# A change to a kernel

A Trainium2 kernel in Tile. Each change is traced through the code before it is run; then its result is given, and at the end why.

## The inputs

The reference program's inputs, by name, type and shape:

~~~text
x: float32 [1, 4096, 512]
ctx_1024: float32 [1, 3202, 512]
itok_BxS2_4_31999: int32 [1, 3202]
ctxb_2048x64: float32 [1, 3202, 64]
L0_xattn_A: float32 [64, 64]
L0_xattn_Bmat: float32 [512, 64]
L0_xattn_Cmat: float32 [64, 512]
L0_xattn_W_in: float32 [512, 512]
L0_xattn_b_in: float32 [512]
L0_xattn_W_qkv: float32 [1536, 512]
L0_xattn_b_qkv: float32 [1536]
L0_xattn_W_o: float32 [512, 512]
L0_xattn_b_o: float32 [512]
L0_xattn_W_prog: float32 [512, 64]
L0_xattn_b_prog: float32 [512]
L0_xattn_g1: float32 [512]
L0_xattn_beta1: float32 [512]
L0_xattn_g2: float32 [512]
L0_xattn_beta2: float32 [512]
~~~

## The kernel

This version passes the check below. Parts that the changes do not touch are left out, as marked.

~~~python
import heapq
from contextlib import ExitStack
from functools import partial
import concourse.bass as bass
import concourse.tile as tile
from concourse import mybir
from concourse.masks import make_identity
from concourse._compat import with_exitstack
F32 = mybir.dt.float32
BF16 = mybir.dt.bfloat16
I32 = mybir.dt.int32
AF = mybir.ActivationFunctionType
# ... lines 13 to 16 left out
T, S2, H, NH, HD, NS = 4096, 3202, 512, 8, 64, 64
P = 128
NC = H // P
NCH = 26
CK = 128
NDC = NCH // 2
REST = S2 - (NCH - 1) * CK
GC = 4
QB = 512
NQB = T // QB
NT = QB // P
QU = QB // 2
LAG = 4
EPS = 1e-5
L = 16
LT = 4
# ... lines 33 to 38 stand in the diff
QSTEP, RSTEP = 12 * STEP, 12 * STEP
def keys(c):
    return CK if c < NCH - 1 else REST
def blocks(c):
# ... lines 43 to 48 stand in the diff
    KEEP, ALONE = 6000, 30000
    SHIFT = {}
    def __init__(self, rings, held):
        self.rings = rings
        self.taken = {r: list(held.get(r, ())) for r in rings}
        self.pieces, self.givers = {}, {}
    def add(self, name, engine, cost, run, after=(), due=0, take=(), give=(), kind=None):
        assert name not in self.pieces, name
        sort = name if isinstance(name, str) else name[0]
        if sort in ("row", "query", "rows", "queries"):
            sort += "." + name[-1]
        due += self.SHIFT.get(sort, 0)
        self.pieces[name] = dict(
            name=name, engine=engine, cost=cost, run=run, after=after, due=due, take=take,
            give=give, kind=kind, at=len(self.pieces),
        )
        for g in give:
            self.givers[g] = self.givers.get(g, 0) + 1
    def order(self):
# ... lines 68 to 77 left out
        free = dict.fromkeys(self.LATE, 0)
        last, now, events, out = None, 0, [], []
# ... lines 80 to 86 left out
        while len(out) < len(pieces):
            for e in self.LATE:
                if free[e] > now:
# ... lines 90 to 106 left out
                if e == "PE":
                    if p["kind"] != last:
                        cost += self.LEAVE if p["kind"] else self.ENTER
                    last = p["kind"]
# ... lines 111 to 119 left out
            now = events[0][0]
            while events and events[0][0] <= now:
                _, late, _, p = heapq.heappop(events)
# ... lines 123 to 155 left out
):
    nc = tc.nc
    dram = ctx.enter_context(tc.tile_pool(name="dram", bufs=1, space=DRAM))
    x1d = dram.tile([T, H], F32, name="x1d")
    kd = dram.tile([NC, NDC, P, 2 * CK], F32, name="kd")
    vd = dram.tile([NC, NDC, CK, 2, P], F32, name="vd")
    const = ctx.enter_context(tc.tile_pool(name="const", bufs=1))
    u = const.tile([P, L, NCK], F32, name="u")
    END = NCK - QU // L
    nc.gpsimd.memset(u[NS:, :, END:], 0.0)
    ident = const.tile([P, P], F32, name="ident")
    make_identity(nc, ident)
    ones = const.tile([P, HD], F32, name="ones")
    nc.vector.memset(ones, 1.0)
    twice = const.tile([P, HD], F32, name="twice")
    nc.vector.tensor_tensor(twice, ident[:, :HD], ident[:, HD:], ALU.add)
    shifts = const.tile([P, NQB * NC], F32, name="shifts")
    kx = const.tile([P, NC, HD], F32, name="kx")
    vx = const.tile([P, H], F32, name="vx")
    nc.gpsimd.memset(vx, 0.0)
    neg_half = const.tile([P, 1], F32, name="neg_half")
    nc.gpsimd.memset(neg_half, -0.5)
    g1s = const.tile([P, NC], F32, name="g1s")
    be1s = const.tile([P, NC], F32, name="be1s")
    g2s = const.tile([P, NC], F32, name="g2s")
    be2s = const.tile([P, NC], F32, name="be2s")
    bqkv = const.tile([P, 3 * NC], F32, name="bqkv")
    wc = const.tile([P, NC, NS], F32, name="wc")
    bu = const.tile([P, 1], F32, name="bu")
# ... lines 185 to 191 stand in the diff
    kv = actx.enter_context(tc.tile_pool(name="kv", bufs=1))
    wq = kv.tile([P, NC, H], F32, name="wq")
    wo = kv.tile([P, NC, H], F32, name="wo")
    ln = actx.enter_context(tc.tile_pool(name="ln", bufs=2))
    def stats(xt, n, name, pool=None):
        pool = pool or ln
        st = pool.tile([P, nc.vector.BN_STATS_DIM], F32, tag="st", name=f"st_{name}")
# ... lines 199 to 202 left out
    def factors(mv, n, name, pool=None):
# ... lines 204 to 209 left out
        nc.gpsimd.tensor_scalar(
            nmr[:n], mv[:n, 0:1], rstd[:n], -1.0, ALU.mult, ALU.mult
        )
        return rstd, nmr
    def scaled(xt, fs, n, name, pool=None):
        rstd, nmr = fs
        xh = (pool or ln).tile([P, H], F32, tag="xh", name=f"xh_{name}")
        nc.scalar.activation(
            xh[:n], xt[:n], AF.Identity, bias=nmr[:n], scale=rstd[:n]
        )
        return xh
    def normalize(xt, n, name, later=False, pool=None):
        fs = factors(stats(xt, n, name, pool), n, name, pool)
        last = partial(scaled, xt, fs, n, name, pool)
        return last if later else last()
    def transposes(pool, tag, xh, n, name):
        name = f"tp_{name}"
        tp = pool.tile([P, NC, P], F32, tag=tag, name=name) if pool else m_tile([P, NC, P], name)
        for c in range(NC):
            nc.tensor.transpose(
                tp[:, c, :n], xh[:n, c * P : (c + 1) * P], ident[:n, :n]
            )
        return tp[:, :, :n]
    xp_ = actx.enter_context(tc.tile_pool(name="xp", bufs=2))
    xnp = actx.enter_context(tc.tile_pool(name="xnp", bufs=2))
# ... lines 235 to 241 left out
    qt = {}
# ... lines 243 to 248 left out
        for half in range(2):
# ... lines 250 to 262 left out
        qt[Q, hp] = t
    first_xns = []
    def first_queries(x0):
        xns = []
        for half in range(2):
            xn = xnp.tile([P, NC, QU], F32, tag="xn", name=f"xn_0_{half}")
            xns.append(xn)
            for t in range(NT // 2):
                name = f"x{half * QU + t * P}"
                last = normalize(x0[:, half * (NT // 2) + t, :], P, name, later=True)
                yield
                yield
                xh = last()
# ... lines 276 to 284 left out
        for _ in pieces:
# ... lines 286 to 289 left out
    m_pools.append(prep.enter_context(tc.tile_pool(name="ps_p", bufs=1, space=PSUM)))
    wp = prep.enter_context(tc.tile_pool(name="wkv", bufs=1))
    cin = prep.enter_context(tc.tile_pool(name="cin", bufs=3))
# ... lines 293 to 298 left out
    def fetch_w(k, queue, part=slice(0, NC)):
# ... lines 300 to 328 left out
    def side():
# ... lines 330 to 393 left out
        sums = wp.tile([P, NS], F32, name="sums")
# ... lines 395 to 408 left out
        for dst, left, right in (
            (modb, mean, wp_t),
            (rowb, ones[:, 0:1], weighted(wo, bias[:, 2 * NC :], "rowv")),
        ):
# ... lines 413 to 428 left out
    def turn_chunk(c):
        if c < NCH:
# ... lines 431 to 434 left out
            copy = nc.vector.tensor_copy if c % 2 else nc.scalar.copy
            copy(cts[g][:, :, o : o + n], transposes(kps, "t", xhs.pop(c), n, f"c{c}"))
    with tc.manual_schedule():
# ... lines 438 to 456 left out
        for c in range(NCH):
# ... lines 458 to 462 left out
            parts = 1 if c < NCH - 1 else 2
# ... lines 464 to 486 left out
            if c < GC:
                if c == 1:
                    gain(1, wk)
                for _ in range((0, 1, 1, 1)[c]):
# ... lines 491 to 493 left out
            if c % GC < GC - 1 and c < NCH - 1:
                continue
            n_g = o + n
            for hp in range(NC):
                pk = kps.tile([P, 512], F32, tag="k", name=f"pk_{g}_{hp}")
# ... lines 499 to 506 left out
                ks = cin.tile([P, GC * CK], F32, tag="ks", name=f"ks_{g}_{hp}")
                nc.scalar.activation(
                    ks[:, :n_g], pk[:, :n_g], AF.Identity, bias=bias[:, NC + hp : NC + hp + 1]
                )
                for b in range(g * GC, c + 1, 2):
                    m, k = blocks(b // 2) * CK, key0(b) - key0(g * GC)
                    nc.sync.dma_start(kd[hp, b // 2, :, :m], ks[:, k : k + m])
                if g == 0:
                    nc.gpsimd.tensor_copy(kx[:, hp, REST:], ks[:, : HD - REST])
                elif c == NCH - 1:
                    nc.gpsimd.tensor_copy(kx[:, hp, :REST], ks[:, CK : CK + REST])
                for _ in range(2 if g > 1 else 1):
                    next(work, None)
        left = sum(1 for _ in work)
        assert left == 0, left
    prep.close()
    lctx = ctx.enter_context(ExitStack())
    ps_s = lctx.enter_context(tc.tile_pool(name="ps_s", bufs=2, space=PSUM))
    ps_n = lctx.enter_context(tc.tile_pool(name="ps_n", bufs=1, space=PSUM))
    m_pools[:] = [ps_m, ps_n]
    ps_o = lctx.enter_context(tc.tile_pool(name="ps_o", bufs=1, space=PSUM))
# ... lines 528 to 546 stand in the diff
                        skip_group_check=True,
                    )
        w["ps"][c] = s
    def sample(w):
        Q, hp, half = w["at"]
        s = w["sample"] = ps_s.tile([P, 2, 2, QU], F32, tag="s", name=f"sm_{w['name']}")
        q = qt[Q, hp].rearrange("p (h t j) -> p t h j", h=2, t=2)
        for t in range(2):
            for a in range(2):
                r = slice(a * HD, (a + 1) * HD)
                nc.tensor.matmul(
                    s[t * HD : (t + 1) * HD, a, 0, :],
# ... lines 559 to 567 left out
    def spread(w):
        for part in range(2):
            for a in range(2):
                r = slice(a * HD, (a + 1) * HD)
                nc.tensor.matmul(
                    w["sample"][part * HD : (part + 1) * HD, a, 1, :HD],
                    w["m"][r].to_broadcast([HD, HD]),
# ... lines 575 to 579 left out
    def base(w):
        nc.vector.tensor_reduce(
            w["shift"], w["sample"][:, :, 1, :HD], AX.XY, ALU.max, negate=True
        )
    def extra(w):
        t = extras[w["at"][:2]] = accp.tile([P, 2, 2, P], F32, tag="extra", name=f"x_{w['name']}", bufs=4)
        nc.scalar.activation(
# ... lines 587 to 602 stand in the diff
        engine.tensor_tensor(
            w["acc"][:, :, :nb, :], t[:, :, :nb, :], before[:, :, :nb, :], ALU.add
        )
    def fold(w):
        acc = w["acc"]
# ... lines 608 to 641 stand in the diff
        else:
            w["pd"] = [m_tile([P, 512], f"pd_{w['name']}_{k}") for k in range(2)]
# ... lines 644 to 703 stand in the diff
            for k, n in (("st", nc.vector.BN_STATS_DIM), ("mv", nc.vector.BN_AGGR_DIM), ("rstd", 1), ("nm", 1)):
                v[k] = ln.tile([P, n], F32, tag=f"{k}_2", name=f"{k}_{name}")
            nc.vector.bn_stats(v["st"], get())
            nc.vector.bn_aggr(v["mv"], v["st"])
        def factors_(v):
            nc.gpsimd.tensor_scalar(v["rstd"], v["mv"][:, 1:2], EPS, None, ALU.add)
            nc.gpsimd.tensor_tensor(v["rstd"], v["rstd"], neg_half, ALU.pow)
            nc.gpsimd.tensor_scalar(v["nm"], v["mv"][:, 0:1], v["rstd"], -1.0, ALU.mult, ALU.mult)
        def scaled_(v, get, t):
            if t == 0:
                for w, name in zip(vs, names):
                    w["xh"] = ln.tile([P, H], F32, tag="xh", name=f"xh_{name}")
            nc.scalar.activation(v["xh"], get(), AF.Identity, bias=v["nm"], scale=v["rstd"])
        for t, (k, v) in enumerate(zip(ks, vs)):
            plan.add((*k, "stats"), "DVE", 870, partial(stats_, v, gets[t], names[t]), [after[t]],
                     d + t, ["fs"])
            plan.add((*k, "factors"), "POOL", 1050, partial(factors_, v), [(*k, "stats")], d + 2000)
            plan.add((*k, "scaled"), "ACT", 800, partial(scaled_, v, gets[t], t),
                     [(*k, "factors")] + ([(*ks[0], "scaled")] if t else []), d + 3 * STEP + t,
                     [] if t else ["xh", "xh"], [("fs", (*k, "stats")), gives[t]])
        return vs
    def queries(plan, Q, d):
        xns, copied = [], []
        for half in range(2):
            ks = [("query", Q, half * 2 + t) for t in range(2)]
            at = [Q * QB + half * QU + t * P for t in range(2)]
            k2, vs, w = ("queries", Q, half), [{}, {}], {}
            def load(v, r):
                v["x"] = xp_.tile([P, H], F32, tag="x", name=f"x_{r}", bufs=4)
                nc.sync.dma_start(v["x"], x[r : r + P, :])
            for t in range(2):
                plan.add((*ks[t], "load"), "SP", 60, partial(load, vs[t], at[t]), [from_(d - 2 * STEP)],
                         d - 2 * STEP, ["x"])
            nv = norm_pieces(plan, ks, [lambda v=v: v["x"] for v in vs], d, [(*k, "load") for k in ks],
                             [f"x{r}" for r in at], [("x", (*k, "load")) for k in ks])
            def turn(half=half, nv=nv, at=at, w=w):
                xn = xnp.tile([P, NC, QU], F32, tag="xn", name=f"xn_{Q}_{half}")
                xns.append(xn)
                w["turns"] = [turned(xn, nv[t]["xh"], t, f"x{at[t]}") for t in range(2)]
                for one in w["turns"]:
                    next(one)
            plan.add((*k2, "turn"), "PE", 1050, turn, [(*k, "scaled") for k in ks], d + 4 * STEP,
                     ["m", "m", "xn"], [("xh", (*ks[0], "scaled"))])
            for t in range(2):
                plan.add((*ks[t], "copy"), "ACT", 560, lambda t=t, w=w: next(w["turns"][t], None),
                         [(*k2, "turn")], d + 5 * STEP + t, [], [("m", (*k2, "turn"))])
                copied.append((*ks[t], "copy"))
            d += 2 * QSTEP
        head_pieces(plan, Q, range(NC), xns, copied, d, QSTEP // 2,
                    [("xn", ("queries", Q, half, "turn")) for half in range(2)])
    def head_pieces(plan, Q, hps, xns, copied, d, apart, xn_):
        for hp in hps:
# ... lines 756 to 759 left out
            plan.add(("heads", Q, hp), "PE", 3700, head, copied, d, ["m", "q"], xn_)
# ... lines 761 to 763 left out
    def project(plan, Q, halves, d, index):
        for half in halves:
            ks = [("row", Q, half * 2 + t) for t in range(2)]
            at = [Q * QB + half * QU + t * P for t in range(2)]
            k2, vs, w = ("rows", Q, half), [{}, {}], {}
            now = plan.ALONE if Q == NQB - 1 else 0
            def load(v, r):
                v["x"] = xp_.tile([P, H], F32, tag="x", name=f"xr_{r}", bufs=4)
                nc.sync.dma_start(v["x"], x[r : r + P, :])
            def row(v):
                nc.gpsimd.tensor_tensor(v["x"], v["x"], rowb, ALU.add)
            def outs(half=half, vs=vs, at=at):
                for t, v in enumerate(vs):
                    v["pa"] = m_tile([P, H], f"pa_{at[t]}")
                    for c in range(NC):
                        nc.tensor.matmul(
                            v["pa"],
                            o_t[Q, c, half][:, t * P : (t + 1) * P],
                            wo[:, c, :],
                            start=(c == 0),
                            stop=(c == NC - 1),
                        )
            def x1_(v, r):
                v["x1"] = xp_.tile([P, H], F32, tag="x1", name=f"x1_{r}")
                nc.vector.tensor_tensor(v["x1"], v["pa"], v["x"], ALU.add)
            def mod(v):
# ... lines 790 to 803 stand in the diff
            nv = norm_pieces(plan, ks, [lambda v=v: v["x1"] for v in vs], d + STEP, [(*k, "x1") for k in ks],
                             [f"y{r}" for r in at], [("x1", (*k2, "outs"))] * 2)
            for t in range(2):
                plan.add((*ks[t], "mod"), "POOL", 1280, partial(mod, vs[t]), [(*ks[t], "x1")], d + 2 * STEP,
                         [], [("x1", (*k2, "outs"))])
                plan.add((*ks[t], "store"), "SP", 60, partial(store, vs[t], at[t]), [(*ks[t], "mod")],
                         d + 3 * STEP, [], [("x", (*ks[t], "load"))])
            def turn(vs=vs, nv=nv, at=at):
                for t, v in enumerate(vs):
                    v["tp"] = transposes(None, "m", nv[t]["xh"], P, f"y{at[t]}")
            def copy(t, vs=vs, w=w, at=at):
                if t == 0:
                    w["xn"] = xp_.tile([P, 2, NC, P], F32, tag="xn2", name=f"xn2_{at[0]}", bufs=1)
                nc.scalar.copy(w["xn"][:, t], vs[t]["tp"])
            def inputs(w=w, at=at):
                w["pu"] = m_tile([P, P], f"pu_{at[0]}")
                for c in range(NC):
                    for t in range(2):
                        nc.tensor.matmul(
                            w["pu"][t * NS : (t + 1) * NS], wc[:, c, :], w["xn"][:, t, c, :],
                            start=(c == 0), stop=(c == NC - 1), skip_group_check=True,
                        )
            def kept(t, w=w, at=at):
                to, c0 = divmod(at[t] // L, NCK)
                hs, of = slice(to * NS, (to + 1) * NS), slice(t * NS, (t + 1) * NS)
                nc.scalar.activation(
# ... lines 830 to 833 left out
                    scale=2.0,
                )
            plan.add((*k2, "turn"), "PE", 1050, turn, [(*k, "scaled") for k in ks], d + 5 * STEP - now,
                     ["m", "m", "xn2"], [("xh", (*ks[0], "scaled"))])
            for t in range(2):
                plan.add((*ks[t], "copy"), "ACT", 560, partial(copy, t),
                         [(*k2, "turn")] + ([(*ks[0], "copy")] if t else []), d + 6 * STEP + t, [],
                         [("m", (*k2, "turn"))])
            plan.add((*k2, "inputs"), "PE", 700, inputs, [(*k, "copy") for k in ks], d + 7 * STEP - now,
                     ["m"], [("xn2", (*k2, "turn"))])
            for t in range(2):
                plan.add((*ks[t], "kept"), "ACT", 280, partial(kept, t), [(*k2, "inputs")],
                         d + 8 * STEP + t, [], [("m", (*k2, "inputs"))])
            d += 2 * RSTEP
# ... lines 848 to 870 stand in the diff
    outr = out.rearrange("(v c j) o -> v j c o", v=2, j=L)
    counts = (NCK, END)
    sv, rows, xl = {}, {}, []
    LAST = T - QU
    def fetch(j):
        if j not in rows:
            rows[j] = sp_.tile([P, 2, H], F32, tag="s", name=f"row_{j}")
        for v, n in enumerate(counts):
            nc.sync.dma_start(rows[j][:n, v, :], x1r[v, j, :n])
    def last_fetch():
        for g in range(2):
            r = LAST + g * P
            t = xp_.tile([P, H], F32, tag="x", name=f"xr_{r}", bufs=4)
            nc.sync.dma_start(t, x[r : r + P, :])
            xl.append(t)
    def open_scan():
        t = qp.tile([P, QB], F32, tag="q", name="c2")
# ... lines 888 to 890 left out
        one = xnp.tile([P, 8, NCK], F32, tag="xn", name="scan_1")
# ... lines 892 to 895 left out
        two = xnp.tile([P, 1024], F32, tag="xn", name="scan_2")
        at_ = 0
# ... lines 898 to 901 left out
        ):
            sv[name] = two[:, at_ : at_ + n]
            at_ += n
        assert at_ <= 1024
    def on_a(z, right, **how):
        for v in range(2):
            r = slice(v * NS, (v + 1) * NS)
            nc.tensor.matmul(z[r], a_t[r, r], right[r], stop=True, skip_group_check=True, **how)
# ... lines 910 to 916 left out
    def sweep(k, start, end, d=0, pace=0, after=()):
        def bank(q):
            return sv["za" if k == "a" else "z"][q % 2]
        def at_(j):
# ... lines 921 to 962 left out
    def products(j, s, part=slice(0, H)):
        for g in range(2):
            for v in range(2):
                r, to = slice(v * NS, (v + 1) * NS), slice(g * HD, (g + 1) * HD)
# ... lines 967 to 970 left out
    def outputs(j):
        n = counts[1]
        spread = j % 3 < 2
        def row(v):
# ... lines 975 to 1006 left out
        nc.vector.tensor_reduce(bad, ok, AX.X, ALU.add, negate=True)
# ... lines 1008 to 1029 left out
    def last_rows(plan, d):
        n = len(units) - 1
        v = dict(x1={}, xh={}, tp={}, pu={}, fs={})
        def wide():
            t = sp_.tile([P, 2, H], F32, tag="s", name="xn_l")
            v["xn"] = [t[:, g, :].rearrange("p (c k) -> p c k", c=NC) for g in range(2)]
            sv["y"] = sp_.tile([P, 2, H], F32, tag="s", name="y_l")
        def x1_(g):
            if g == 0:
                wide()
            v["x1"][g] = xp_.tile([P, H], F32, tag="x1", name=f"x1_l{g}")
            nc.vector.tensor_tensor(v["x1"][g], sv["yb"][g], xl[g], ALU.add)
# ... lines 1042 to 1051 left out
                    nc.tensor.transpose(tp[:, c, :], v["xh"][g][:, c * P : (c + 1) * P], ident)
# ... lines 1053 to 1071 left out
            nc.gpsimd.tensor_tensor(xl[g], v["x1"][g], modb, ALU.add)
# ... lines 1073 to 1095 left out
        for g in range(2):
            plan.add(("last", NC - 1, g), "PE", 950, partial(last_products, NC - 1, [g]),
                     [("scale", n, g), ("last", NC - 2)], d + g)
            plan.add(("l.x1", g), "DVE", 690, partial(x1_, g), [("last", NC - 1, g), "rows"] + ([("l.x1", 0)] if g else []), d + g,
                     ["x1"] + ([] if g else ["p", "p"]))
            plan.add(("l.stats", g), "DVE", 870, partial(stats_, g), [("l.x1", g)], d + g)
            plan.add(("l.factors", g), "POOL", 1100, partial(factors_, g), [("l.stats", g)], d + g)
            plan.add(("l.scaled", g), "ACT", 800, partial(scaled_, g), [("l.factors", g)], d + g)
            mt = [] if g else ["mt"]
            plan.add(("l.turn", g), "PE", 570, partial(turn_, g), [("l.scaled", g), "close"], d + g, mt)
            plan.add(("l.copy", g), "ACT", 590, partial(copy_, g), [("l.turn", g)], d + g, [],
                     [] if g else [("mt", ("l.turn", g))])
            plan.add(("l.inputs", g), "PE", 1050, partial(inputs_, g), [("l.copy", g)], d + g, mt)
            plan.add(("l.kept", g), "DVE", 350 if g else 500, partial(kept_, g), [("l.inputs", g)],
                     d + g, [], [] if g else [("mt", ("l.inputs", g))])
            plan.add(("l.mod", g), "POOL", 1250, partial(mod_, g), [("l.x1", g), ("l.factors", 1)],
                     d + 6 * STEP)
            plan.add(("l.store", g), "SP", 350, partial(store_, g), [("l.mod", g)], d + 6 * STEP)
        plan.add("l.terms", "PE", 1100, terms_, [("l.kept", g) for g in range(2)], d, ["mt"], [], "quarters")
        for t in range(PRE + LT):
            if t:
                plan.add(("l.z", t), "PE", 150, partial(on_, t), [("l.h", t - 1)], d, [], [], "quarters")
            plan.add(("l.tanh", t), "ACT", 180, partial(tanh_, t), [("l.z", t) if t else "l.terms"], d)
            plan.add(("l.h", t), "DVE", 180, partial(h_, t), [("l.tanh", t)], d)
        plan.add("l.from", "DVE", 180, from_, [("l.h", PRE)], d + 7 * STEP)
        plan.add("l.states", "DVE", 290, states_, [("l.h", PRE + LT - 1)], d, [], [("mt", "l.terms")])
    def last_ys(name):
        sl = sv["sl"]
        for g in range(2):
            hs = slice(g * NS, (g + 1) * NS)
# ... lines 1126 to 1128 left out
    def last_output(g):
        nc.vector.scalar_tensor_tensor(
            xl[g], sv["pyl", g], 0.5, xl[g], ALU.mult, ALU.add
        )
        queue = nc.scalar if g else nc.sync
        queue.dma_start(out[LAST + g * P : LAST + (g + 1) * P, :], xl[g])
    def neighbours():
        sl = sv["sl"]
        nc.vector.tensor_copy(sl[:NS, 0:1], sv["end0"][NS:, END : END + 1])
# ... lines 1138 to 1151 stand in the diff
        w["shift"] = shifts[:, Q * NC + hp : Q * NC + hp + 1]
        q = [("q", Q, hp)] if Q or hp else []
        first = i if half == 0 else index[Q, hp, 0]
        if half == 0:
            d = max(s0 - REF, 0) * STEP
            plan.add(("sample", i), "PE", 440, partial(sample, w), q, d, ["s"],
                     [("q", ("heads", Q, hp))], "quarters")
            plan.add(("maximum", i), "DVE", 680, partial(maximum, w), [("sample", i)], d + 1000,
                     ["max"])
            plan.add(("spread", i), "PE", 130, partial(spread, w), [("maximum", i)], d + 1000, [],
                     [("max", ("maximum", i))], "quarters")
# ... lines 1163 to 1173 stand in the diff
                     [("scores", i, c), ("base", first)], d + 1000, ["p"],
                     [("s", ("scores", i, c))])
# ... lines 1176 to 1184 stand in the diff
                dve = w["last"] or c not in POOL_SUMS
                before = {1: ("weights", i, 0), 2: ("rest", i)}.get(c, ("add", i, c - 1))
                plan.add(("add", i, c), "DVE" if dve else "POOL", (100 + 1200 * part) if dve else 2382,
                         partial(add, w, c, nc.vector if dve else nc.gpsimd),
                         [("weights", i, c), before], d + 1200,
                         ["acc"] if c == 1 else [],
                         [p] + ([("p", ("weights", i, 0))] if c == 1 else []))
            if c == 1:
                plan.add(("rest", i), "DVE", 700, partial(rest, w), [("add", i, 1), ("extra", first)],
                         d + 1300, [], [("extra", ("extra", first))])
        d += 2000
        finish(w, i, d - 40 * STEP if w["last"] else d, plan)
        return d
    def drain(plan):
        n = len(units) - 1
        d = len(steps) * STEP
        stored = [("row", NQB - 1, t, "store") for t in range(NT // 2)]
        plan.add("fetch", "SP", 500, last_fetch, stored + [("weights", n, NDC - 1)], d, ["x", "x"])
# ... lines 1203 to 1205 left out
        plan.add("rows", "POOL", 2560, rows_, ["fetch"], d + 4 * STEP)
        kept_ = [("row", NQB - 1, t, "kept") for t in range(NT // 2)]
        a0 = d + (LAG + 2 - 6 * NDC) * STEP + 4000
        plan.add("c2", "SP", 200, open_scan, [("heads", NQB - 1, NC - 1)], a0 - 6 * STEP, ["xn", "xn", "q"])
        plan.add("open", "DVE", 600, first_scan, ["c2", ("whole", n - 4), *kept_], a0, ["m", "m"])
        for p in sweep("a", None, "end1", a0 + 1000, A_PACE, ["open"]):
            plan.add(*p)
        plan.add("start", "SP", 0, ready_scan, ["fetch", ("sums", n)], d - 2 * STEP, ["s"])
        plan.add("yb", "SP", 0, ready_rows, [("whole", n - 1)], a0, ["m", "m"])
        plan.add("py1", "SP", 0, ready_py, ["start", ("whole", n)], d, ["s"])
        for c in range(NC - 1):
            i = units.index((NQB - 1, c, 1))
            plan.add(("last", c), "PE", 1900, partial(last_products, c),
                     ["yb", ("scale", i, 0)] + ([("last", c - 1)] if c else []), d + 8 * STEP + c)
        for j in range(L):
            plan.add(("fetch", j), "SP", 100, partial(fetch, j),
                     ["fetch", ("product", n, j // 2)], d + (5 + j / 2) * STEP, ["p"])
# ... lines 1223 to 1229 left out
            sv["py"][0] = [ps_n.tile([P, H], F32, tag="m", name="py_n"), two[:, 0, :]]
# ... lines 1231 to 1252 left out
        for name, new, old, count, bad, of in (
            ("b", lambda: sv["end0"][:, 1:], lambda: sv["end1"][:, 1:], NCK, "bad", [("b", "end")]),
            ("l", lambda: sv["sl"][:, : P : LT], lambda: sv["st"], P // LT, "badl",
             ["l.near", "l.from", ("differ", "b", 2)]),
        ):
# ... lines 1258 to 1280 left out
    def attend():
        flat = [rows[j].rearrange("p v h -> p (v h)") for j in range(L)]
        banks = [b for pair in sv["py"][::-1] for b in pair]
        po = sv["pyl"]
        xt, xh = (rows[13][:, v, :] for v in range(2))
        xn, q4 = (rows[14][:, v, :].rearrange("p (c k) -> p c k", c=NC) for v in range(2))
# ... lines 1287 to 1294 left out
        tops, top, dens, den = few(NDC + 1), few(1), few(NDC + 1), few(1)
        def wide(c):
            return REST if c == NDC else blocks(c) * CK
# ... lines 1298 to 1315 left out
        with tc.For_i(0, T, P) as r:
# ... lines 1317 to 1329 left out
            for hp in range(NC):
# ... lines 1331 to 1333 left out
                for a in range(2):
                    h = slice(a * HD, (a + 1) * HD)
                    for c in range(NDC + 1):
                        ps = banks[c % 2][:, : wide(c)]
# ... lines 1338 to 1349 left out
                    for c in range(NDC + 1):
                        nc.vector.tensor_scalar(s(c), s(c), den, None, ALU.mult)
                        n = min(wide(c), CK)
                        nb = wide(c) // n
# ... lines 1354 to 1357 left out
                        nc.scalar.copy(
                            pt[:n, :nb], banks[2][:n, : nb * P].rearrange("p (b k) -> p b k", b=nb)
                        )
                        for b in range(nb):
                            vb = v(c)[:, b, h] if c < NDC else vx[:, hp * P + a * HD :][:, :HD]
                            nc.tensor.matmul(
                                po[h, :P], vb[:n], pt[:n, b, :],
                                start=(c == 0 and b == 0), stop=(c == NDC),
                            )
                    nc.scalar.copy(o4[h, hp, :], po[h, :P])
# ... lines 1368 to 1374 left out
            for c in range(NC):
                nc.tensor.matmul(
                    banks[1][:NS, :P], wc[:, c, :], xn[:, c, :], start=(c == 0), stop=(c == NC - 1)
                )
            nc.scalar.activation(us, banks[1][:NS, :P], AF.Identity, bias=bu2[:NS], scale=2.0)
            nc.sync.dma_start(ud[:, bass.ds(r, P)], us)
        for half in range(2):
            hs = slice(half * NS, (half + 1) * NS)
            for part in range(2):
                a = (2 * half + part) * 1024
                n = min(1024, LAST - a)
                c0 = part * 1024 // L
                nc.sync.dma_start(flat[part][hs, :n], ud[:, a : a + n])
                nc.vector.tensor_copy(
                    u[hs, :, c0 : c0 + n // L].rearrange("s j c -> s c j"),
                    flat[part][hs, :n].rearrange("s (c j) -> s c j", j=L),
                )
            a = LAST + half * P - PRE - 1
            nc.sync.dma_start(sv["ul"][hs], ud[:, a : a + PRE + 1 + P])
        for k in ("end0", "sl"):
# ... lines 1395 to 1407 stand in the diff
        head_pieces(plan, 0, range(1, NC), first_xns, [], 4 * STEP, 4 * STEP,
                    [("xn", ("first", half)) for half in range(2)])
        index = {at_: i for i, at_ in enumerate(units)}
# ... lines 1411 to 1421 stand in the diff
            piece()
        pbad = m_tile([P, H], "pbad")
        for i, t in enumerate((sv["bad"], sv["badl"], sv["badr"])):
            nc.tensor.matmul(
                pbad[0:1, 0:1], t, ones[:, 0:1], start=(i == 0), stop=(i == 2)
            )
        nbad = small.tile([1, 1], I32, tag="nbad", name="nbad")
        nc.vector.tensor_copy(nbad, pbad[0:1, 0:1])
    n = nc.values_load(nbad[0:1, 0:1], min_val=0, max_val=P * (NCK + P // LT + 3 * len(units)))
    with tc.If(n > 0):
# ... lines 1432 to 1445 left out
        with tc.For_i(0, 2 * P // LT, 1):
            sl, th, h = sv["sl"], sv["thl"], sv["hw"][:, : P // LT]
            for j in range(LT):
                z = sv["z"][j // 4][:, j % 4, : P // LT]
                nc.tensor.matmul(z, a_t, sl[:, j : j + P - LT + 1 : LT], start=True, stop=True)
                nc.scalar.activation(th, z, AF.Tanh, scale=0.5)
                nc.vector.scalar_tensor_tensor(h, th, 1.0, z, ALU.add, ALU.mult)
# ... lines 1453 to 1509 left out
~~~

## The check

Each version is built for the chip and then run in the instruction-level simulator with its race detector on. The run must end, and the outputs must be finite and agree with the reference within bounds. A version can fail by a data race, a semaphore race, a deadlock, NaN or inf, wrong values, a read of memory that it has not written, or a refusal by the build. The simulator fills memory that was never written with NaN and refuses most reads of bytes that still belong to an earlier tile. Tile gives a tile its slot at its first write; tiles of one tag take their slots in the order in which the code first writes them, while other ready work may be reordered; a deadlock over slots is found when the kernel is built.

## Change 1, to the kernel above

~~~diff
--- before.py
+++ after.py
@@ -33,6 +33,7 @@
 PRE = 16
 NCK = T // L // 2
 NP = 18
+NKV, AHEAD_K, AHEAD_V = 10, 6, 4
 TOL = 2.0**-21
 RISE = 2.0**60
 STEP = 2150
@@ -43,6 +44,14 @@
     return 2 if c < NDC - 1 else 1
 def key0(c):
     return c * CK
+def wide(Q):
+    return Q < NQB - 1
+def chunks(Q, c):
+    if wide(Q):
+        return c // 2, (c % 2,)
+    return c, range(blocks(c))
+def last_step(Q, c):
+    return min(2 * c + 1, NCH - 2) if wide(Q) else c
 class Plan:
     LATE = {"PE": 110, "DVE": 130, "ACT": 110, "POOL": 100, "SP": 3000}
     ENTER, LEAVE = 110, 147
@@ -185,7 +194,7 @@
     bu2 = const.tile([P, 1], F32, name="bu2")
     rowb = const.tile([P, H], F32, name="rowb")
     modb = const.tile([P, H], F32, name="modb")
-    rises = const.tile([P, 6 * NC * NQB], F32, name="rises")
+    rises = const.tile([P, 3 * NC * (NQB + 1)], F32, name="rises")
     a_t = const.tile([P, P], F32, name="a_t")
     nc.vector.memset(a_t, 0.0)
     actx = ctx.enter_context(ExitStack())
@@ -528,19 +537,21 @@
     accp = actx.enter_context(tc.tile_pool(name="accp", bufs=2))
     op = actx.enter_context(tc.tile_pool(name="op", bufs=6))
     small = actx.enter_context(tc.tile_pool(name="small", bufs=2))
-    kp = lctx.enter_context(tc.tile_pool(name="kp", bufs=NDC))
+    kp = lctx.enter_context(tc.tile_pool(name="kp", bufs=NKV))
     sp_ = lctx.enter_context(tc.tile_pool(name="sp_", bufs=NP))
     o_t = {}
     def scores(w, c):
-        q = w["q"]
+        Q, q = w["at"][0], w["q"]
         s = ps_s.tile([P, 2, 2, QU], F32, tag="s", name=f"s_{w['name']}_{c}")
-        for b in range(blocks(c)):
+        dc, bs = chunks(Q, c)
+        k = kts[w["i"], dc]
+        for b in bs:
             for k0 in (0, HD):
                 for a in range(2):
-                    r = slice(a * HD, (a + 1) * HD)
+                    r, h = slice(a * HD, (a + 1) * HD), slice(k0, k0 + HD)
                     nc.tensor.matmul(
-                        s[k0 : k0 + HD, a, b, :],
-                        kts[(*w["at"][:2], c)][r, b * CK + k0 : b * CK + k0 + HD],
+                        s[h, a].rearrange("p b j -> p (b j)") if wide(Q) else s[h, a, b, :],
+                        k[r, b * CK + k0 : b * CK + k0 + HD],
                         q[r],
                         start=True,
                         stop=True,
@@ -587,16 +598,22 @@
             t, w["sample"][:, :, 0, :].rearrange("p a (h j) -> p a h j", h=2), AF.Exp, bias=w["shift"]
         )
     def rest(w):
-        t = extras[w["at"][:2]][:, :, w["at"][2], :]
+        t = extras[w["at"][:2]]
+        if not wide(w["at"][0]):
+            t = t[:, :, w["at"][2], :]
         for k in range(2):
-            r, to = slice(k * HD, k * HD + REST), w["acc"][:, :, 0, k * P : (k + 1) * P]
+            r, to = slice(k * HD, k * HD + REST), w["acc"][:, :, :, k * P : (k + 1) * P]
+            if not wide(w["at"][0]):
+                to = to[:, :, 0, :]
             nc.vector.tensor_tensor(to[r], t[r], to[r], ALU.add)
+    def filled(w, c):
+        return 2 if wide(w["at"][0]) else blocks(c)
     def weights(w, c):
-        nb = blocks(c)
+        nb = filled(w, c)
         t = w["s"][c] = sp_.tile([CK, 2, 2, QU], F32, tag="s", name=f"p_{w['name']}_{c}")
         nc.scalar.activation(t[:, :, :nb, :], w["ps"][c][:, :, :nb, :], AF.Exp, bias=w["shift"])
     def add(w, c, engine):
-        nb, t = blocks(c), w["s"][c]
+        nb, t = filled(w, c), w["s"][c]
         before = w["s"][0] if c == 1 else w["acc"]
         if c == 1:
             w["acc"] = accp.tile([CK, 2, 2, QU], F32, tag="acc", name=f"acc_{w['name']}", bufs=3)
@@ -608,34 +625,41 @@
         nc.gpsimd.tensor_tensor(acc[:, :, 0, :], acc[:, :, 0, :], acc[:, :, 1, :], ALU.add)
     def product(w, c):
         Q, hp, half = w["at"]
-        t = w["s"][c]
+        t, n = w["s"][c], w["steps"]
         if c == 0:
             w["po"] = ps_o.tile([P, 2, 2 * QU], F32, tag="o", name=f"po_{w['name']}")
-        if c == NDC - 1:
+        if c == n - 1:
             for a in range(2):
                 for k in range(2):
-                    r = slice(k * HD, (k + 1) * HD)
+                    r, to = slice(k * HD, (k + 1) * HD), w["po"][a * HD : (a + 1) * HD, k, :]
+                    if wide(Q):
+                        to = to.rearrange("p (h t j) -> p h t j", h=2, t=2)[:, :, k, :]
+                        right = extras[Q, hp][r, a]
+                    else:
+                        to, right = to[:, k * P : (k + 1) * P], extras[Q, hp][r, a, half, :]
                     nc.tensor.matmul(
-                        w["po"][a * HD : (a + 1) * HD, k, k * P : (k + 1) * P],
+                        to,
                         vx[r, hp * P + a * HD : hp * P + (a + 1) * HD],
-                        extras[Q, hp][r, a, half, :],
+                        right,
                         start=False,
                         stop=False,
                         skip_group_check=True,
                     )
-        for b in range(blocks(c)):
+        dc, bs = chunks(Q, c)
+        for b in bs:
             for a in range(2):
                 for k in range(2):
-                    r = slice(k * HD, (k + 1) * HD)
+                    r, h = slice(k * HD, (k + 1) * HD), slice(a * HD, (a + 1) * HD)
                     nc.tensor.matmul(
-                        w["po"][a * HD : (a + 1) * HD, k, :QU],
-                        vts[Q, hp, c][r, b, a * HD : (a + 1) * HD],
-                        t[r, a, b, :],
+                        w["po"][h, k, : w["n"]],
+                        vts[w["i"], dc][r, b, h],
+                        t[r, a].rearrange("p b j -> p (b j)") if wide(Q) else t[r, a, b, :],
                         start=(c == 0 and b == 0),
-                        stop=(c == NDC - 1),
+                        stop=(c == n - 1),
                         skip_group_check=True,
                     )
     def sums(w):
+        n = w["n"]
         if w["last"]:
             both = ps_s.tile([P, 2, 512], F32, tag="s", name="pd_last")
             w["pd"] = [both[:, k] for k in range(2)]
@@ -644,60 +668,69 @@
         for a in range(2):
             for k, (k0, k1) in enumerate(((0, HD), (HD, P))):
                 nc.tensor.matmul(
-                    w["pd"][k][a * HD : (a + 1) * HD, :QU],
+                    w["pd"][k][a * HD : (a + 1) * HD, :n],
                     ones[k0:k1],
-                    w["acc"][k0:k1, a, 0, :],
+                    w["acc"][k0:k1, a].rearrange("p b j -> p (b j)")[:, :n],
                     start=True,
                     stop=True,
                 )
     def output(w):
         Q, hp, half = w["at"]
-        o = o_t[Q, hp, half] = op.tile([P, QU], F32, tag="o", name=f"o_{w['name']}", bufs=12)
-        nc.scalar.copy(o, w["po"][:, 0, :QU])
+        if half == 0:
+            t = op.tile([P, QB], F32, tag="o", name=f"o_{w['name']}")
+            for h in range(2):
+                o_t[Q, hp, h] = t[:, h * QU : (h + 1) * QU]
+            o_t[Q, hp] = t
+        w["o"] = o_t[Q, hp] if wide(Q) else o_t[Q, hp, half]
+        nc.scalar.copy(w["o"], w["po"][:, 0, : w["n"]])
     def join(w):
-        o = o_t[w["at"]]
-        nc.vector.tensor_tensor(o, w["po"][:, 1, :QU], o, ALU.add)
+        nc.vector.tensor_tensor(w["o"], w["po"][:, 1, : w["n"]], w["o"], ALU.add)
     def finish(w, i, d, plan):
-        name = w["name"]
-        last = w["last"]
+        name, n, at_ = w["name"], w["n"], w["at"]
+        last, much = w["last"], n // QU
         ring = "s" if last else "m"
         def denominators(k):
             if k == 0:
-                w["rd"] = op.tile([P, QU], F32, tag="rd", name=f"rd_{name}", bufs=2)
-            to = w["pd"][k][:, :QU] if k else w["rd"]
+                w["rd"] = op.tile([P, QB], F32, tag="rd", name=f"rd_{name}", bufs=2)[:, :n]
+            to = w["pd"][k][:, :n] if k else w["rd"]
             nc.scalar.activation(
-                to, w["pd"][k][:, :QU], AF.Copy, accum_out=rises[:, 3 * i + k : 3 * i + k + 1]
+                to, w["pd"][k][:, :n], AF.Copy, accum_out=rises[:, 3 * i + k : 3 * i + k + 1]
             )
         def whole():
-            nc.vector.tensor_tensor(w["rd"], w["pd"][1][:, :QU], w["rd"], ALU.add)
+            nc.vector.tensor_tensor(w["rd"], w["pd"][1][:, :n], w["rd"], ALU.add)
         def inverse(part):
             nc.vector.reciprocal(w["rd"][:, part], w["rd"][:, part])
         def fall():
             nc.vector.tensor_reduce(rises[:, 3 * i + 2 : 3 * i + 3], w["rd"], AX.X, ALU.add)
         def scale(part):
-            o = o_t[w["at"]][:, part]
-            nc.vector.tensor_tensor(o, o, w["rd"][:, part], ALU.mult)
-        plan.add(("output", i), "ACT", 360, partial(output, w), [("product", i, NDC - 1)], d, ["o_"])
-        plan.add(("join", i), "DVE", 430, partial(join, w), [("output", i)], d + 500, [],
+            nc.vector.tensor_tensor(w["o"][:, part], w["o"][:, part], w["rd"][:, part], ALU.mult)
+        end = w["steps"] - 1
+        plan.add(("output", i), "ACT", 120 + 240 * much, partial(output, w), [("product", i, end)], d,
+                 ["o_"] if at_[2] == 0 else [])
+        plan.add(("join", i), "DVE", 170 + 260 * much, partial(join, w), [("output", i)], d + 500, [],
                  [("o", ("product", i, 0))])
-        plan.add(("fold", i), "POOL", 1250, partial(fold, w), [("add", i, NDC - 1)], d + 500)
-        plan.add(("sums", i), "PE", 450, partial(sums, w), [("fold", i)], d + 1000,
+        if not wide(at_[0]):
+            plan.add(("fold", i), "POOL", 1250, partial(fold, w), [("add", i, end)], d + 500)
+        plan.add(("sums", i), "PE", 450 * much, partial(sums, w),
+                 [("add", i, end) if wide(at_[0]) else ("fold", i)], d + 1000,
                  ["s"] if last else ["m", "m"], [("acc", ("add", i, 1))], "quarters")
         for k in range(2):
-            plan.add(("den", i, k), "ACT", 420, partial(denominators, k), [("den", i, 0) if k else ("sums", i)], d + 2500 + k,
+            plan.add(("den", i, k), "ACT", 360 + 220 * much, partial(denominators, k),
+                     [("den", i, 0) if k else ("sums", i)], d + 2500 + k,
                      [] if k else ["rd"], [(ring, ("sums", i))])
-        plan.add(("whole", i), "DVE", 430, whole, [("den", i, 1)], d + 3000, [], [(ring, ("sums", i))])
-        parts = [slice(t * P, (t + 1) * P) for t in range(2)] if last else [slice(0, QU)]
-        for t, part in enumerate(parts):
+        plan.add(("whole", i), "DVE", 170 + 260 * much, whole, [("den", i, 1)], d + 3000, [], [(ring, ("sums", i))])
+        wd = P if last else QU
+        parts_ = [slice(k, k + wd) for k in range(0, n, wd)]
+        for t, part in enumerate(parts_):
             plan.add(("inverse", i, t), "DVE", 950 if last else 1750, partial(inverse, part),
                      [("whole", i)], d + 5000 + t)
             plan.add(("scale", i, t), "DVE", 400, partial(scale, part),
                      [("inverse", i, t), ("join", i)], d + 5000 + t if last else d + 8000, [],
                      [("rd", ("den", i, 0))])
-        plan.add(("fall", i), "DVE", 340, fall, [("inverse", i, t) for t in range(len(parts))],
+        plan.add(("fall", i), "DVE", 100 + 270 * much, fall, [("inverse", i, t) for t in range(len(parts_))],
                  d + 9000, [], [("rd", ("den", i, 0))])
     def from_(d):
-        return ("scores", *divmod(min(int(d / STEP), len(steps) - 1), NDC))
+        return ("scores", *steps[max(0, min(int(d / STEP), len(steps) - 1))])
     def norm_pieces(plan, ks, gets, d, after, names, gives):
         vs = [{}, {}]
         def stats_(v, get, name):
@@ -790,14 +823,14 @@
                 nc.gpsimd.tensor_tensor(v["x"], v["x1"], modb, ALU.add)
             def store(v, r):
                 nc.sync.dma_start(x1d[r : r + P, :], v["x"])
-            units_ = [index[Q, c, half] for c in range(NC)]
+            units_ = [index[Q, c, 0 if wide(Q) else half] for c in range(NC)]
             for t in range(2):
                 plan.add((*ks[t], "load"), "SP", 60, partial(load, vs[t], at[t]), [from_(d - 4 * STEP)],
                          d - 4 * STEP + t, ["x"])
                 plan.add((*ks[t], "row"), "POOL", 1300, partial(row, vs[t]), [(*ks[t], "load")], d - STEP)
             plan.add((*k2, "outs"), "PE", 7200, outs,
-                     [("scale", i, 0) for i in units_] + [(*k, "row") for k in ks], d - now,
-                     ["m", "m", "x1", "x1"], [("o_", ("output", i)) for i in units_])
+                     [("scale", i, half if wide(Q) else 0) for i in units_] + [(*k, "row") for k in ks], d - now,
+                     ["m", "m", "x1", "x1"], [("o_", ("output", i)) for i in units_ if wide(Q)])
             for t in range(2):
                 plan.add((*ks[t], "x1"), "DVE", 680, partial(x1_, vs[t], at[t]), [(*k2, "outs")],
                          d + STEP + t, [], [("m", (*k2, "outs"))])
@@ -848,23 +881,22 @@
     kts, vts = {}, {}
     def load_k(i, c):
         Q, hp, half = units[i]
-        if half == 0 or Q == NQB - 1:
-            t = kp.tile([P, 2 * CK], F32, tag="k", name=f"k_{Q}_{hp}_{half}_{c}")
-            n = blocks(c) * CK
-            nc.sync.dma_start(t[:, :n], kd[hp, c, :, :n])
-            kts[Q, hp, c] = t
+        t = kts[i, c] = kp.tile([P, 2 * CK], F32, tag="k", name=f"k_{Q}_{hp}_{half}_{c}")
+        n = blocks(c) * CK
+        nc.sync.dma_start(t[:, :n], kd[hp, c, :, :n])
     def load_v(i, c):
         Q, hp, half = units[i]
-        if half == 0 or Q == NQB - 1:
-            t = kp.tile([CK, 2, P], F32, tag="v", name=f"v_{Q}_{hp}_{half}_{c}")
-            n = blocks(c)
-            nc.sync.dma_start(t[:, :n], vd[hp, c, :, :n])
-            vts[Q, hp, c] = t
-    units = [(Q, hp, half) for Q in range(NQB - 1) for hp in range(NC) for half in range(2)]
+        t = vts[i, c] = kp.tile([CK, 2, P], F32, tag="v", name=f"v_{Q}_{hp}_{half}_{c}")
+        n = blocks(c)
+        nc.sync.dma_start(t[:, :n], vd[hp, c, :, :n])
+    units = [(Q, hp, 0) for Q in range(NQB - 1) for hp in range(NC)]
     units += [(NQB - 1, hp, half) for half in range(2) for hp in range(NC)]
-    steps = [(i, c) for i in range(len(units)) for c in range(NDC)]
-    AHEAD_K, AHEAD, REF = 10, 6, 5
-    POOL_SUMS = (2, 6, 10)
+    lengths = [NCH - 1 if wide(Q) else NDC for Q, _, _ in units]
+    begins = [sum(lengths[:i]) for i in range(len(units))]
+    steps = [(i, c) for i, n in enumerate(lengths) for c in range(n)]
+    loads = [(i, c) for i in range(len(units)) for c in range(NDC)]
+    REF = 5
+    POOL_SUMS = range(2, NCH - 2, 4)
     A_PACE, B_PACE = 1500, 1900
     ws, extras = {}, {}
     x1r = x1d.rearrange("(v c j) o -> v j c o", v=2, j=L)
@@ -1138,14 +1170,19 @@
         nc.vector.tensor_copy(sl[NS:, 0:1], sl[:NS, P:])
     def unit(plan, i):
         Q, hp, half = units[i]
-        w = ws[i] = dict(name=f"{Q}_{hp}_{half}", at=units[i], s={}, ps={}, last=i == len(units) - 1)
-        s0 = i * NDC
+        w = ws[i] = dict(
+            name=f"{Q}_{hp}_{half}", at=units[i], i=i, s={}, ps={}, last=i == len(units) - 1,
+            steps=lengths[i], n=QB if wide(Q) else QU,
+        )
+        s0 = begins[i]
         def scores_(c):
-            g = s0 + c
-            for load, ahead in ((load_k, AHEAD_K), (load_v, AHEAD)):
-                if g + ahead < len(steps):
-                    load(*steps[g + ahead])
-            w["q"] = qt[Q, hp][:, half * QU : (half + 1) * QU]
+            dc, bs = chunks(Q, c)
+            if bs[0] == 0:
+                at_ = i * NDC + dc
+                for load, ahead in ((load_k, AHEAD_K), (load_v, AHEAD_V)):
+                    if at_ + ahead < len(loads):
+                        load(*loads[at_ + ahead])
+            w["q"] = qt[Q, hp][:, half * QU :][:, : w["n"]]
             scores(w, c)
         def product_(c):
             product(w, c)
@@ -1163,11 +1200,17 @@
             plan.add(("base", i), "DVE", 280, partial(base, w), [("spread", i)], d + 1000)
             plan.add(("extra", i), "ACT", 640, partial(extra, w), [("base", i)], d + 1000, ["extra"],
                      [("s", ("sample", i))])
-        for c in range(NDC):
+        end = w["steps"] - 1
+        for c in range(w["steps"]):
             d = (s0 + c) * STEP
-            g = s0 + c - NDC + AHEAD
-            old = [("product", *divmod(g, NDC))] if g >= 0 else []
-            part = blocks(c) / 2
+            dc, bs = chunks(Q, c)
+            old = i * NDC + dc + AHEAD_V - NKV
+            if bs[0] == 0 and old >= 0:
+                j, old_ = loads[old]
+                old = [("product", j, last_step(units[j][0], old_))]
+            else:
+                old = []
+            part = 1 if wide(Q) else blocks(c) / 2
             plan.add(("scores", i, c), "PE", 864 * part, partial(scores_, c), q + old, d, ["s"],
                      [("q", ("heads", Q, hp))], "quarters")
             plan.add(("weights", i, c), "ACT", 200 + 861 * part, partial(weights, w, c),
@@ -1176,9 +1219,9 @@
             d += LAG * STEP
             p = ("p", ("weights", i, c))
             more, gives = [], [p]
-            if c == NDC - 1:
+            if c == end:
                 more, gives = [("extra", first)], [p, ("extra", ("extra", first))]
-            plan.add(("product", i, c), "PE", 864 if part == 1 else 650, partial(product_, c),
+            plan.add(("product", i, c), "PE", 432 + 432 * part + (220 if c == end else 0), partial(product_, c),
                      [("weights", i, c)] + ([("product", i, c - 1)] if c else []) + more,
                      d + 1000, [] if c else ["o"], gives, "quarters")
             if c:
@@ -1395,13 +1438,13 @@
             nc.vector.memset(sv[k], 0.0)
     with tc.manual_schedule():
         for g in range(AHEAD_K):
-            load_k(*steps[g])
-        for g in range(AHEAD):
-            load_v(*steps[g])
+            load_k(*loads[g])
+        for g in range(AHEAD_V):
+            load_v(*loads[g])
         plan = Plan(
             dict(
                 s=2, m=2, mt=1, o=1, p=NP, acc=3, extra=4, q=6, x=4, x1=2, xn2=1, fs=2,
-                xn=2, xh=2, max=2, rd=2, o_=12,
+                xn=2, xh=2, max=2, rd=2, o_=6,
             ),
             dict(q=[("heads", 0, 0)], xn=[("first", half) for half in range(2)]),
         )
@@ -1411,11 +1454,11 @@
         for i, (Q, hp, half) in enumerate(units):
             d = unit(plan, i)
             if (hp, half) == (1, 0) and Q + 1 < NQB:
-                queries(plan, Q + 1, i * NDC * STEP)
+                queries(plan, Q + 1, begins[i] * STEP)
             if Q == NQB - 1:
                 if (hp, half) == (NC - 1, 0):
                     project(plan, Q, range(1), d + 4 * STEP, index)
-            elif (hp, half) == (NC - 1, 1):
+            elif hp == NC - 1:
                 project(plan, Q, range(2), d + 4 * STEP, index)
         drain(plan)
         for piece in plan.order():
~~~

### Trace

1. Hunks in order.
- Constants `NKV, AHEAD_K, AHEAD_V = 10, 6, 4`.
- Helpers `wide`, `chunks`, `last_step`.
- `rises` goes to `3 * NC * (NQB + 1)` columns.
- Pool `kp` goes from 13 to 10 buffers (tags `k`, `v`). `scores` writes PSUM `s` 512 queries wide for Q < 7.
- `weights` and `add` cover both halves through `filled`, and `rest` through `wide`.
- `product` and `sums` write `po` and `pd` up to 512 columns.
- `output`, `join`, `finish`: one [P, 512] `o` tile per head pair, `rd` at 512, and `fold` skipped when wide.
- `from_` indexes `steps`. `project` takes other unit indices and `o_` gives.
- Loads are keyed by unit. New `units`, `lengths`, `begins`, `loads`, `POOL_SUMS`.
- `unit` gets new load triggers and a new `old` dependency. The ring `o_` is 6. The unit loop changes.

2. Units and chunks. Units are 7*4 = 28 wide plus 8 narrow, 36 in all. Wide length is 25 and narrow 13, so `steps` holds 700 + 104 = 804 and `loads` 36*13 = 468. Wide c=0 gives (0, (0,)), c=1 gives (0, (1,)), c=23 gives (11, (1,)), c=24 gives (12, (0,)). `blocks(12)` is 1, so block 1 of dc 12, which is never loaded, is never read. All 25 full chunks are covered once; the 2 REST keys stay with `extras`.

3. Are the wide score operands legal? `s[h, a]` is [64, 2, 256], contiguous and flattened to 512 fp32 = 2 KiB, exactly bank `a`. The moving operand is `q[r]`, 512 columns. The Trainium skill (PSUM) allows 512 fp32 per matmul and forbids different row tiles in one bank at once. The row tile is `a` and so is the bank, so the two never share one. Column tiles k0 = 0 and 64 use disjoint quadrants. Closed.

4. Does the meaning of the third axis mix up? Narrow: it is the key block. Wide: it is the query half. `weights` fills both halves for every wide c, 24 included, since `filled` returns 2. `add` at c=1 writes the whole `acc` from s[0] and s[1]. No unwritten column is read.

5. `rest`, wide. `sample` arranges q as `p (h t j) -> p t h j`, so partition half t of extras holds queries h*256 + t*128 + j. `to` is `acc[:, :, :, k*P:(k+1)*P]`, and axis 2 is h. For k=1, rows 64 to 65 of extras [2, 2, 2, 128] meet acc rows 64 to 65 at queries h*256 + 128 + j. They match, and both SBUF inputs start in the same quadrant. The narrow path indexes 0 on axis 2, as its block-0 accumulator needs.

6. `product`, wide. c=0 starts banks k=0 and k=1 for each `a` with 512 columns; c=1 has start False because c != 0. Bits cleared by the start are set over all 512 columns by the same write. At c=24 the extras matmul goes to `[:, :, k, :]`, a [64, 2, 128] view at columns h*256 + k*128, with `extras[Q, hp][r, a]` of the same shape. It precedes the last V chunk with start False and adds. The sum is complete. Row tile k matches bank k.

7. `sums`. Wide reads the flattened `acc` at 512 columns; `("add", i, 24)` replaces `fold`, and every chunk is added without a second block to fold. Narrow uses `[:, :256]`, which is axis value 0, after the fold. `pd` tiles are [P, 512] in both branches. The numerator and denominator therefore cover the same keys.

8. `rises`. The largest index is 3*35 + 2 = 107, and the width is 3*4*9 = 108. Every unit writes three columns, so none is left as NaN. The old width of 192 was 3*64 units, the same relation. The lines that read it are left out; `max_val` uses `3 * len(units)`.

9. `output` and the `o_` slots. half == 0 allocates t and defines `o_t[Q, hp, 0]`, `o_t[Q, hp, 1]` and `o_t[Q, hp]`. For Q=7, units run half 0 for all hp and then half 1, so half 1 finds its view already present. Takes occur only for half 0. Wide outs give the slot in both halves, each waiting on `("scale", i, half)`, and 512/256 gives parts 0 and 1, so both names exist. Q=7 takes 4 and never gives. Does that starve? Six slots: Q=6's four plus two of Q=7; the third waits for Q=6's second `outs`, whose `after` list holds only Q=6 scales and its own rows. There is no cycle, and after it no later take exists.

10. Scale names elsewhere: `last_products` waits on `("scale", i, 0)` for narrow units (one part), and for the last unit on `("scale", n, g)`, 256/128 = two parts. Present. `("whole", n - 4)`, `("weights", n, NDC - 1)` and `("product", n, j // 2)` with j//2 up to 7 all exist.

11. The k/v ring. Initial loads are K 0..5 and V 0..3. Scores at at_=0 issue K 6 and V 4; every at_ triggers once, because wide triggers only on even c and narrow's bs[0] is always 0. The last ones reach index 467. V load at_+4 reuses the slot of at_-6: `old` = at_ + 4 - 10, with a wait on its last reader. For at_=6: unit 0, load 0, `last_step` 1, product (0,0,1). For load 12 it gives min(25, 24) = 24. Correct.

12. K load at_+6 reuses the slot of at_-4, whose readers are scores 8 wide steps or 4 narrow steps earlier. Could those scores be emitted later? No explicit edge orders scores with scores. An odd wide step has no `old` and may overtake its even partner, but its `kts` entry came from an earlier load, so no missing key arises. The dues run 2150 apart, and `old` itself waits on the product of at_-6, which chains through all earlier products. For at_-4 to still be pending, scores would need to slip four loads; the two-slot `s` ring and the dues speak against it. The ordering lines of `Plan.order` are left out, so this stays a small risk. At worst it would be a build deadlock.

13. At the wide-to-narrow border, narrow at_ = 364 has old 358, unit 27 load 7, product step 15, ten steps back against a lag of about 4.5. Within narrow, old is 6 steps back against 4.5. Still earlier.

14. Space. `kp` goes from 26 to 20 KiB; `op` goes from 14 KiB (12+2 of 1 KiB) to 16 KiB (6+2 of 2 KiB); `rises` shrinks. The net change is down. PSUM tiles are unchanged.

15. Names. `wide` is redefined inside `last_rows` and `attend` only, local to each, so the global serves the others. `attend`'s source of `v(c)` is left out; the printed lines use `rows`. `from_` returns a real step. The `POOL_SUMS` range 2, 6, ..., 22 gives narrow 2, 6, 10; c=24 goes to VectorE. Pool adds touch SBUF only.

16. Weighing. Arithmetic, shapes, banks and slots agree. The riskiest new access is the V load into the slot of at_-6, closed by `old = [("product", j, last_step(...))]`; the K slot at at_-4 rests on score order. A pass is forecast, with a slot deadlock as the leftover.

Verdict before the run: it passes the check (chance of passing: 80 in 100).

### Result

The version passed the check.

## Why change 1 passed

A near version read memory that it had not written, or went out of bounds:

~~~text
RuntimeError: Attempt to read data for sbuf tensor rises_90 (id: 24) accessed memory that's partially uninitialized
~~~

From that version to this one:

~~~diff
--- before.py
+++ after.py
@@ -195,5 +195,5 @@
     rowb = const.tile([P, H], F32, name="rowb")
     modb = const.tile([P, H], F32, name="modb")
-    rises = const.tile([P, 6 * NC * NQB], F32, name="rises")
+    rises = const.tile([P, 3 * NC * (NQB + 1)], F32, name="rises")
     a_t = const.tile([P, P], F32, name="a_t")
     nc.vector.memset(a_t, 0.0)
~~~

The fault of the near version is in the bookkeeping tile `rises`. Each unit writes three columns: `rises[:, 3 * i + k : 3 * i + k + 1]` for k = 0 and 1, and `rises[:, 3 * i + 2 : 3 * i + 3]` in `fall`. The old list had 8 * 4 * 2 = 64 units, so `6 * NC * NQB` = 192 columns were all filled.

The new list has 7 * 4 wide units plus 8 narrow ones, 36 in all, and fills columns 0 to 107. The line `3 * NC * (NQB + 1)` gives 3 * 4 * 9 = 108, exactly that many.

The near version kept 192 columns, so 84 had no writer. Its message, "sbuf tensor rises_90 ... partially uninitialized", fits a later read across the full width. The read itself stands in left-out lines, so that shape is likely. The only differing line is the width. The rule that written bytes must cover a read such as this one comes from the check and the message.

The rest holds because the axis change is consistent. `filled` returns 2 for every wide chunk, so `acc` is fully written. `s[h, a].rearrange(...)` is 512 fp32, one 2 KiB bank, the limit the Trainium skill's PSUM page sets. `last_step` makes a V load wait for the last product that reads the old slot.

On a chip. No chip run of this version is shown, and a pass in the simulator leaves that open.

The trace in hindsight. The forecast was right. Step 8 decided it: largest index 107, width 108, every column written, with the readers marked as left out.

Step 9 is false in "after it no later take exists": by its own count two Q=7 takes fit in the six slots, so the third and fourth both come after Q=6's second `outs`. That `outs` frees Q=6's four slots, so the finding stands.

Step 12 is false in "8 wide steps": the wide slot of at_-4 has two readers, 8 and 7 steps back inside a unit, so its last reader is 7 back.

Step 12 rested on the left-out lines of `Plan.order`. The pass settles its doubt for the build: no slot deadlock arose. The result also agrees with the left-out reader of `rises` in step 8 and with `v(c)` in step 15.

To carry over. When a change alters how many units each write a few columns of a shared statistics tile, recount units times columns against the tile's declared width, since a width left too large exposes unwritten columns to a full-width read.
